# A change to a kernel

A Trainium2 kernel in Tile. Each change is traced through the code before it is run; then its result is given, and at the end why.

## The inputs

From the reference program:

~~~python
kernel_name = 'mk_flamingo_gated_d1_seqx_r8_6d6b5d'
~~~

The reference program's inputs, by name, type and shape:

~~~text
x: float32 [4, 256, 256]
ctx_1024: float32 [4, 256, 128]
g_xattn: float32 [1]
g_ffn: float32 [1]
L0_xattn_Wq: float32 [128, 128]
L0_xattn_bq: float32 [128]
L0_xattn_Wk: float32 [128, 128]
L0_xattn_bk: float32 [128]
L0_ffn_rw1: float32 [256, 128]
L0_ffn_rw2: float32 [128, 8]
L0_ffn_w1: float32 [8, 256, 1024]
L0_ffn_b1: float32 [8, 1024]
L0_ffn_w2: float32 [8, 1024, 256]
L0_ffn_b2: float32 [8, 256]
~~~

## The kernel

This version passes the check below.

~~~python
from contextlib import ExitStack
import concourse.bass as bass
import concourse.tile as tile
from concourse import mybir
from concourse._compat import with_exitstack
from concourse.bass import ts
F32 = mybir.dt.float32
I32 = mybir.dt.int32
AF = mybir.ActivationFunctionType
ALU = mybir.AluOpType
AX = mybir.AxisListType
EPS = 1e-5
@with_exitstack
def gated_xattn_moe_kernel(
    ctx: ExitStack,
    tc: tile.TileContext,
    x: bass.AP,
    ctxT: bass.AP,
    gates: bass.AP,
    wqT: bass.AP,
    wkT: bass.AP,
    bqk: bass.AP,
    rw1: bass.AP,
    rw2: bass.AP,
    w1: bass.AP,
    b1p: bass.AP,
    w2: bass.AP,
    b2: bass.AP,
    out: bass.AP,
):
    nc = tc.nc
    P = 128
    B, L, D = x.shape
    N = ctxT.shape[2]
    DQ = wqT.shape[1]
    R, E = rw2.shape
    I = w1.shape[2]
    T = B * L
    NT = T // P
    LT = L // P
    NN = N // P
    DC = D // P
    IC = I // P
    K = 2
    G = K * NT
    XS = (K * T - E) // P
    NS = E + XS
    SURE = (K * T) // P - E
    assert R == P and DQ == P and ctxT.shape[0] == P and L == N == D
    const = ctx.enter_context(tc.tile_pool(name="const", bufs=1))
    keep = ctx.enter_context(tc.tile_pool(name="keep", bufs=1))
    wpool = ctx.enter_context(tc.tile_pool(name="wpool", bufs=E))
    small = ctx.enter_context(tc.tile_pool(name="small", bufs=4))
    psum = ctx.enter_context(tc.tile_pool(name="psum", bufs=8, space=bass.MemoryType.PSUM))
    dram = ctx.enter_context(tc.tile_pool(name="dram", bufs=1, space=bass.MemoryType.DRAM))
    first = ExitStack()
    early = first.enter_context(tc.tile_pool(name="early", bufs=1))
    work = first.enter_context(tc.tile_pool(name="work", bufs=2))
    def bank(name):
        return psum.tile([P, 512], F32, tag="bank", name=name)
    rows = dram.tile([T, D], F32, name="rows")
    total = out.rearrange("b l d -> (b l) d")
    ctx_sb = early.tile([P, B, N], F32, name="ctx_sb")
    wq_sb = early.tile([P, DQ], F32, name="wq_sb")
    wk_sb = early.tile([P, DQ], F32, name="wk_sb")
    bqk_sb = const.tile([P, 2], F32, name="bqk_sb")
    tg = const.tile([P, 2], F32, name="tg")
    g_sb = const.tile([P, 2], F32, name="g_sb")
    rw1_sb = const.tile([P, DC, R], F32, name="rw1_sb")
    rw2_sb = const.tile([P, E], F32, name="rw2_sb")
    b1_sb = const.tile([P, E, IC], F32, name="b1_sb")
    acc = keep.tile([P, NT, D], F32, name="acc")
    gsum = keep.tile([P, E, D], F32, name="gsum")
    xv = x.rearrange("b (t p) d -> p (b t) d", p=P)
    nc.scalar.dma_start(out=wq_sb, in_=wqT)
    nc.scalar.dma_start(out=wk_sb, in_=wkT)
    for b in range(B):
        nc.sync.dma_start(out=ctx_sb[:, b, :], in_=ctxT[:, b, :])
        nc.scalar.dma_start(out=acc[:, b * LT : (b + 1) * LT, :], in_=xv[:, b * LT : (b + 1) * LT, :])
        if b == 0:
            nc.sync.dma_start(out=bqk_sb, in_=bqk)
    nc.scalar.dma_start(out=g_sb, in_=gates[0].partition_broadcast(P))
    nc.scalar.dma_start(out=rw1_sb, in_=rw1.rearrange("(c p) r -> p c r", p=P))
    nc.scalar.dma_start(out=rw2_sb, in_=rw2)
    nc.scalar.dma_start(out=b1_sb, in_=b1p)
    def weights(s, e):
        w1_sb = wpool.tile([P, DC, I], F32, tag="w1", name=f"w1_{s}")
        w2_sb = wpool.tile([P, IC, D], F32, tag="w2", name=f"w2_{s}")
        if isinstance(e, int):
            src1, src2 = w1[e], w2[e]
        else:
            src1, src2 = w1[bass.ds(e, 1)][0], w2[bass.ds(e, 1)][0]
        nc.sync.dma_start(out=w1_sb, in_=src1.rearrange("(c p) i -> p c i", p=P))
        nc.sync.dma_start(out=w2_sb, in_=src2.rearrange("(c p) d -> p c d", p=P))
        return w1_sb, w2_sb
    ones = const.tile([P, P], F32, name="ones")
    nc.vector.memset(ones, 1.0)
    halves = const.tile([P, 1], F32, name="halves")
    nc.vector.memset(halves, -0.5)
    def iota(shape, pattern, base, channel, name):
        t = const.tile(shape, F32, name=name)
        nc.gpsimd.iota(
            t, pattern=pattern, base=base, channel_multiplier=channel,
            allow_small_or_imprecise_dtypes=True,
        )
        return t
    row = iota([P, P], [[1, P]], 0, 0, "row")
    pid = iota([P, 1], [[0, 1]], 0, 1, "pid")
    ident = const.tile([P, P], F32, name="ident")
    nc.vector.tensor_scalar(ident, row, pid, None, ALU.is_equal)
    before = const.tile([P, P], F32, name="before")
    nc.vector.tensor_scalar(before, row, pid, None, ALU.is_gt)
    iota8 = iota([P, NT, E], [[0, NT], [1, E]], -E, 0, "iota8")
    slot_of = iota([P, G, NS], [[0, G], [1, NS]], 0, 0, "slot_of")
    token1 = iota([P, K, NT], [[0, K], [P, NT]], 1, 1, "token1")
    more = iota([P, E, E - 1], [[0, E], [P, E - 1]], P, 0, "more")
    extra = iota([P, XS, E], [[1, XS], [0, E]], 0, 0, "extra")
    jump = iota([P, E], [[-P, E]], (E - 1) * P, 0, "jump")
    apart = iota([P, 1], [[0, 1]], T + 1, 1, "apart")
    restart = const.tile([P, E, G], F32, name="restart")
    nc.vector.memset(restart, 1.0)
    nc.vector.memset(restart[:, :, 0:1], 0.0)
    nc.gpsimd.memset(gsum, 0.0)
    nc.scalar.activation(tg, g_sb, AF.Tanh)
    qT = early.tile([P, B * N], F32, name="qT")
    kT = early.tile([P, B * N], F32, name="kT")
    ctx_f = ctx_sb.rearrange("p b n -> p (b n)")
    def project(j):
        for dst, w, col in ((qT, wq_sb, 0), (kT, wk_sb, 1)):
            ps = bank(f"qk_{j}_{col}")
            nc.tensor.matmul(ps, lhsT=w, rhs=ctx_f[:, ts(j, 512)], start=True, stop=True)
            nc.scalar.activation(dst[:, ts(j, 512)], ps, AF.Identity, bias=bqk_sb[:, col : col + 1])
    def layernorm(b, name, xn):
        mv = small.tile([P, LT, 2], F32, tag="mv", name=f"mv_{name}")
        rstd = small.tile([P, LT], F32, tag="rstd", name=f"rstd_{name}")
        for t in range(LT):
            st = small.tile([P, 6], F32, tag="st", name=f"st_{name}_{t}")
            nc.vector.bn_stats(st, acc[:, b * LT + t, :])
            nc.vector.bn_aggr(mv[:, t, :], st)
        nc.vector.tensor_scalar(rstd, mv[:, :, 1], EPS, None, ALU.add)
        nc.gpsimd.tensor_tensor(rstd, rstd, halves.to_broadcast([P, LT]), ALU.pow)
        for t in range(LT):
            nc.vector.tensor_scalar(
                xn[:, t, :], acc[:, b * LT + t, :], mv[:, t, 0:1], rstd[:, t : t + 1], ALU.subtract, ALU.mult
            )
    def transposed(name, xn, dst):
        ps = bank(f"tr_{name}")
        for t in range(LT):
            for c in range(DC):
                nc.tensor.transpose(ps[:, c * L + t * P : c * L + (t + 1) * P], xn[:, t, ts(c, P)], ident)
        nc.scalar.copy(dst, ps.rearrange("p (c l) -> p c l", c=DC))
    rT = early.tile([P, T], F32, name="rT")
    atts, xnTs, pres = {}, {}, {}
    def scores(b):
        if (b * N) % 512 == 0:
            project(b * N // 512)
        en = bank(f"en_{b}")
        for m in range(NN):
            nc.tensor.matmul(
                en[:, ts(m, N)], lhsT=qT[:, b * N + m * P : b * N + (m + 1) * P],
                rhs=kT[:, ts(b, N)], start=True, stop=True,
            )
        nmax = small.tile([P, NN], F32, tag="nmax", name=f"nmax_{b}")
        nc.vector.tensor_reduce(
            nmax, en.rearrange("p (m n) -> p m n", m=NN), AX.X, ALU.max, negate=True
        )
        att = work.tile([P, NN, N], F32, tag="att", name=f"att_{b}")
        den = small.tile([P, NN], F32, tag="den", name=f"den_{b}")
        for m in range(NN):
            nc.scalar.activation(
                att[:, m, :], en[:, ts(m, N)], AF.Exp,
                bias=nmax[:, m : m + 1], accum_out=den[:, m : m + 1],
            )
        rden = small.tile([P, NN], F32, tag="rden", name=f"rden_{b}")
        nc.vector.reciprocal(rden, den)
        for m in range(NN):
            nc.vector.tensor_scalar(
                att[:, m, :], att[:, m, :], rden[:, m : m + 1], tg[:, 0:1], ALU.mult, ALU.mult
            )
        atts[b] = att
    def first_norm(b):
        xn = work.tile([P, LT, D], F32, tag="xn", name=f"xn_a{b}")
        layernorm(b, f"a{b}", xn)
        xnT = work.tile([P, NN, L], F32, tag="xnT", name=f"xnT_{b}")
        transposed(f"a{b}", xn, xnT)
        xnTs[b] = xnT
    def attend(b):
        att = atts.pop(b)
        pt = bank(f"pt_{b}")
        for m in range(NN):
            for n in range(NN):
                nc.tensor.transpose(
                    pt[:, n * N + m * P : n * N + (m + 1) * P], att[:, m, ts(n, P)], ident
                )
        attT = work.tile([P, NN, N], F32, tag="attT", name=f"attT_{b}")
        nc.scalar.copy(attT, pt.rearrange("p (n m) -> p n m", n=NN))
        po = bank(f"po_{b}")
        xnT = xnTs.pop(b)
        for t in range(LT):
            for n in range(NN):
                nc.tensor.matmul(
                    po[:, ts(t, N)], lhsT=xnT[:, n, ts(t, P)], rhs=attT[:, n, :],
                    start=(n == 0), stop=(n == NN - 1),
                )
        xb = acc[:, b * LT : (b + 1) * LT, :]
        nc.vector.tensor_tensor(xb, po.rearrange("p (t m) -> p t m", t=LT), xb, ALU.add)
        nc.sync.dma_start(
            out=total[b * L : (b + 1) * L, :].rearrange("(t p) d -> p t d", p=P), in_=xb
        )
    def second_norm(b):
        xn = work.tile([P, LT, D], F32, tag="xf", name=f"xn_f{b}")
        layernorm(b, f"f{b}", xn)
        nc.sync.dma_start(
            out=rows[b * L : (b + 1) * L, :].rearrange("(t p) d -> p t d", p=P), in_=xn
        )
        xT = work.tile([P, DC, L], F32, tag="xT", name=f"xT_{b}")
        transposed(f"f{b}", xn, xT)
        if b % 2 == 0:
            pres[b // 2] = bank(f"r_{b}")
        ps = pres[b // 2][:, ts(b % 2, L)]
        for c in range(DC):
            nc.tensor.matmul(
                ps, lhsT=rw1_sb[:, c, :], rhs=xT[:, c, :], start=(c == 0), stop=(c == DC - 1)
            )
    def logits(b):
        nc.scalar.activation(rT[:, ts(b, L)], pres[b // 2][:, ts(b % 2, L)], AF.Gelu)
        for t in range(b * LT, (b + 1) * LT):
            nc.tensor.matmul(lg[:, ts(t, E)], lhsT=rT[:, ts(t, P)], rhs=rw2_sb, start=True, stop=True)
    static = []
    scores(0)
    first_norm(0)
    scores(1)
    first_norm(1)
    attend(0)
    static.append(weights(0, 0))
    scores(2)
    first_norm(2)
    second_norm(0)
    attend(1)
    static.append(weights(1, 1))
    scores(3)
    first_norm(3)
    second_norm(1)
    attend(2)
    static.append(weights(2, 2))
    second_norm(2)
    attend(3)
    second_norm(3)
    lg = bank("lg")
    for b in range(B):
        logits(b)
    gb1 = const.tile([P, E, IC], F32, name="gb1")
    nc.scalar.activation(gb1, b1_sb, AF.Gelu)
    for e in range(3, E):
        static.append(weights(e, e))
    nc.sync.dma_start(out=gsum[0:1, :, :], in_=b2[None, :, :])
    def rt(name):
        return small.tile([P, NT, E], F32, tag=name, bufs=1, name=name)
    def col(name):
        return small.tile([P, NT, 1], F32, tag=name, bufs=1, name=name)
    def wide(a):
        return a.to_broadcast([P, NT, E])
    lgv = lg[:, 0 : NT * E].rearrange("p (t e) -> p t e", e=E)
    hot = keep.tile([P, E, K, NT], F32, name="hot")
    wgt = keep.tile([P, K, NT], F32, name="wgt")
    choice = keep.tile([P, K, NT], F32, name="choice")
    def top(k, left):
        mk, cand, ohk = col(f"m{k}"), rt(f"cand{k}"), rt(f"oh{k}")
        ik = choice[:, k, :].rearrange("p (t o) -> p t o", o=1)
        nc.vector.tensor_reduce(mk, left, AX.X, ALU.max)
        nc.vector.tensor_tensor(cand, left, wide(mk), ALU.is_equal)
        nc.vector.tensor_tensor(cand, cand, iota8, ALU.mult)
        nc.vector.tensor_reduce(ik, cand, AX.X, ALU.min)
        nc.vector.tensor_tensor(ohk, iota8, wide(ik), ALU.is_equal)
        return mk, ohk
    lmax, oh0 = top(0, lgv)
    prob = rt("prob")
    nc.vector.tensor_tensor(prob, lgv, wide(lmax), ALU.subtract)
    nc.scalar.activation(prob, prob, AF.Exp)
    left = rt("left")
    nc.vector.scalar_tensor_tensor(left, oh0, -2.0, prob, ALU.mult, ALU.add)
    p1, oh1 = top(1, left)
    for k, ohk in enumerate((oh0, oh1)):
        nc.vector.tensor_copy(hot[:, :, k, :], ohk.rearrange("p t e -> p e t"))
    hot_f = hot.rearrange("p e k t -> p e (k t)")
    hot_l = hot.rearrange("p e k t -> p (e k t)")
    cnt = small.tile([P, E], F32, tag="cnt", bufs=1, name="cnt")
    cntk = small.tile([P, E, K], F32, tag="cntk", bufs=1, name="cntk")
    nc.vector.tensor_reduce(cnt, hot_f, AX.X, ALU.add)
    pc = bank("pc")
    nc.tensor.matmul(pc[:, 0:E], lhsT=before, rhs=cnt, start=True, stop=True)
    nc.tensor.matmul(pc[:, E : 2 * E], lhsT=ones, rhs=cnt, start=True, stop=True)
    rank = early.tile([P, E, G], F32, name="rank")
    nc.vector.tensor_tensor_scan(
        rank.rearrange("p e g -> p (e g)"), restart.rearrange("p e g -> p (e g)"), hot_l, 0.0,
        ALU.mult, ALU.add,
    )
    nc.vector.tensor_reduce(cntk, hot, AX.X, ALU.add)
    nc.tensor.matmul(
        pc[:, 2 * E : 4 * E], lhsT=ones, rhs=cntk.rearrange("p e k -> p (e k)"), start=True, stop=True
    )
    act = small.tile([P, 2 * E], F32, tag="act", bufs=1, name="act")
    over = small.tile([P, E, E - 1], F32, tag="over", bufs=1, name="over")
    beyond = small.tile([P, E], F32, tag="beyond", bufs=1, name="beyond")
    upto = small.tile([P, E], F32, tag="upto", bufs=1, name="upto")
    leap = small.tile([P, E], F32, tag="leap", bufs=1, name="leap")
    nc.vector.tensor_tensor(
        over, pc[:, E : 2 * E].rearrange("p (e o) -> p e o", o=1).to_broadcast([P, E, E - 1]), more, ALU.is_gt
    )
    nc.vector.tensor_reduce(beyond, over, AX.X, ALU.add)
    nc.vector.tensor_tensor_scan(upto, ones[:, 0:E], beyond, 0.0, ALU.mult, ALU.add)
    nc.vector.tensor_tensor(leap, upto, beyond, ALU.subtract)
    nc.vector.scalar_tensor_tensor(leap, leap, float(P), jump, ALU.mult, ALU.add)
    def by_group(a):
        return a.rearrange("p (e o) -> p e o", o=1).to_broadcast([P, E, G])
    nc.vector.tensor_tensor(rank, rank, by_group(pc[:, 0:E]), ALU.add)
    far = early.tile([P, E, G], F32, name="far")
    nc.vector.scalar_tensor_tensor(
        far, rank, float(P), by_group(leap), ALU.is_gt, ALU.mult
    )
    nc.vector.tensor_tensor(far, far, rank, ALU.add)
    nc.vector.tensor_tensor(far, far, hot_f, ALU.mult)
    posf = small.tile([P, G], F32, tag="posf", bufs=1, name="posf")
    home = small.tile([P, G], F32, tag="home", bufs=1, name="home")
    pos = small.tile([P, G], I32, tag="pos", bufs=1, name="pos")
    q_of = small.tile([P, G], I32, tag="q_of", bufs=1, name="q_of")
    s_of = small.tile([P, G, 1], I32, tag="s_of", bufs=1, name="s_of")
    qf = small.tile([P, G], F32, tag="qf", bufs=1, name="qf")
    nc.vector.tensor_reduce(posf, far.rearrange("p e g -> p g e"), AX.X, ALU.add)
    nc.vector.tensor_scalar(
        home, choice.rearrange("p k t -> p (k t)"), float(P), float(E * P - 1), ALU.mult, ALU.add
    )
    nc.vector.tensor_tensor(pos, posf, home, ALU.add)
    nc.vector.tensor_scalar(
        s_of.rearrange("p g o -> p (g o)"), pos, P.bit_length() - 1, None, ALU.arith_shift_right
    )
    nc.vector.tensor_scalar(q_of, pos, P - 1, None, ALU.bitwise_and)
    nc.vector.tensor_copy(qf, q_of)
    nc.vector.tensor_scalar(act, pc[:, 2 * E : 4 * E], 0.5, None, ALU.is_gt)
    lsum = col("lsum")
    nc.vector.tensor_reduce(lsum, prob, AX.X, ALU.add)
    w0 = wgt[:, 0, :].rearrange("p (t o) -> p t o", o=1)
    w1v = wgt[:, 1, :].rearrange("p (t o) -> p t o", o=1)
    nc.vector.reciprocal(w0, lsum)
    nc.vector.tensor_scalar(w0, w0, tg[:, 1:2], None, ALU.mult)
    nc.vector.tensor_tensor(w1v, w0, p1, ALU.mult)
    put = early.tile([P, G, NS, 2], F32, name="put")
    pick = early.tile([P, G, NS], F32, name="pick")
    nc.vector.tensor_tensor(pick, slot_of, s_of.to_broadcast([P, G, NS]), ALU.is_equal)
    def by_slot(a):
        return a.rearrange("p k (t o) -> p (k t) o", o=1).to_broadcast([P, G, NS])
    nc.vector.tensor_tensor(put[:, :, :, 0], pick, by_slot(token1), ALU.mult)
    nc.vector.tensor_tensor(put[:, :, :, 1], pick, by_slot(wgt), ALU.mult)
    inv = bank("inv")
    for g in range(G):
        hq = work.tile([P, P], F32, tag="hq", bufs=4, name=f"hq_{g}")
        nc.vector.tensor_scalar(hq, row, qf[:, g : g + 1], None, ALU.is_equal)
        nc.tensor.matmul(
            inv[:, 0 : 2 * NS], lhsT=hq, rhs=put[:, g, :, :].rearrange("p s v -> p (s v)"),
            start=(g == 0), stop=(g == G - 1),
        )
    invv = inv[:, 0 : 2 * NS].rearrange("p (s v) -> p s v", v=2)
    take = keep.tile([P, NS], I32, name="take")
    give = keep.tile([P, NS], I32, name="give")
    padf = small.tile([P, NS], F32, tag="padf", bufs=1, name="padf")
    share = keep.tile([P, NS], F32, name="share")
    nc.vector.tensor_scalar(take, invv[:, :, 0], -1.0, 0.0, ALU.add, ALU.max)
    nc.vector.tensor_scalar(padf, invv[:, :, 0], 0.0, apart, ALU.is_equal, ALU.mult)
    nc.vector.scalar_tensor_tensor(give, invv[:, :, 0], -1.0, padf, ALU.add, ALU.add)
    nc.vector.tensor_copy(share, invv[:, :, 1])
    past = small.tile([1, XS, E], F32, tag="past", bufs=1, name="past")
    whof = small.tile([1, XS], F32, tag="whof", bufs=1, name="whof")
    who = keep.tile([1, XS + 1], I32, name="who")
    nc.vector.tensor_tensor(
        past, extra[0:1], upto[0:1, :].rearrange("p (o e) -> p o e", o=1).to_broadcast([1, XS, E]), ALU.is_ge
    )
    nc.vector.tensor_reduce(whof, past, AX.X, ALU.add)
    nc.vector.tensor_scalar(who[:, 0:XS], whof, float(E - 1), None, ALU.min)
    nc.vector.tensor_copy(who[:, XS : XS + 1], upto[0:1, E - 1 : E])
    first.close()
    slotp = ctx.enter_context(tc.tile_pool(name="slotp", bufs=3))
    def gather(s):
        xg = slotp.tile([P, D], F32, tag="xg", name=f"xg_{s}")
        nc.gpsimd.indirect_dma_start(
            out=xg, out_offset=None, in_=rows[:, :],
            in_offset=bass.IndirectOffsetOnAxis(ap=take[:, s : s + 1], axis=0),
        )
        ps = bank(f"xt_{s}")
        for c in range(DC):
            nc.tensor.transpose(ps[:, ts(c, P)], xg[:, ts(c, P)], ident)
        xs = slotp.tile([P, DC, P], F32, tag="xs", name=f"xs_{s}")
        nc.vector.tensor_copy(xs, ps[:, 0:D].rearrange("p (c l) -> p c l", c=DC))
        return xs
    def first_layer(s, w1_sb, bias, gbias, xs):
        hT = slotp.tile([P, IC, P], F32, tag="hT", name=f"hT_{s}")
        for h in range(2):
            ps = bank(f"h_{s}_{h}")
            for i in range(IC // 2):
                ch = h * (IC // 2) + i
                for c in range(DC):
                    nc.tensor.matmul(
                        ps[:, ts(i, P)], lhsT=w1_sb[:, c, ts(ch, P)], rhs=xs[:, c, :],
                        start=(c == 0), stop=(c == DC - 1),
                    )
                nc.scalar.activation(hT[:, ch, :], ps[:, ts(i, P)], AF.Gelu, bias=bias[:, ch : ch + 1])
            half = hT[:, h * (IC // 2) : (h + 1) * (IC // 2), :]
            nc.vector.tensor_tensor(
                half, half,
                gbias[:, h * (IC // 2) : (h + 1) * (IC // 2)].rearrange("p (i o) -> p i o", o=1)
                .to_broadcast([P, IC // 2, P]), ALU.subtract,
            )
        return hT
    def second_layer(s, w2_sb, hT):
        ps = bank(f"y_{s}")
        for i in range(IC):
            nc.tensor.matmul(ps[:, 0:D], lhsT=hT[:, i, :], rhs=w2_sb[:, i, :], start=(i == 0), stop=(i == IC - 1))
        ys = slotp.tile([P, D], F32, tag="ys", name=f"ys_{s}")
        nc.vector.tensor_scalar(ys, ps[:, 0:D], share[:, s : s + 1], None, ALU.mult)
        nc.gpsimd.indirect_dma_start(
            out=total[:, :], out_offset=bass.IndirectOffsetOnAxis(ap=give[:, s : s + 1], axis=0),
            in_=ys, in_offset=None, compute_op=ALU.add, bounds_check=T - 1, oob_is_err=False,
        )
    def bias_path(e):
        w2_sb = static[e][1]
        for c in range(IC):
            nc.vector.scalar_tensor_tensor(
                gsum[:, e, :], w2_sb[:, c, :], gb1[:, e, c : c + 1], gsum[:, e, :], ALU.mult, ALU.add
            )
    def constant_terms():
        both = keep.tile([P, K, D], F32, name="both")
        for k in range(K):
            for e in range(E):
                a = act[:, e * K + k : e * K + k + 1]
                if e == 0:
                    nc.vector.tensor_scalar(both[:, k, :], gsum[:, e, :], a, None, ALU.mult)
                else:
                    nc.vector.scalar_tensor_tensor(both[:, k, :], gsum[:, e, :], a, both[:, k, :], ALU.mult, ALU.add)
        ps = bank("cst")
        nc.tensor.matmul(ps, lhsT=ones, rhs=both.rearrange("p k d -> p (k d)"), start=True, stop=True)
        sums = keep.tile([P, K, D], F32, name="sums")
        nc.vector.tensor_copy(sums, ps.rearrange("p (k d) -> p k d", k=K))
        for t in range(NT):
            nc.vector.tensor_scalar(acc[:, t, :], sums[:, 0, :], wgt[:, 0, t : t + 1], None, ALU.mult)
            nc.vector.scalar_tensor_tensor(
                acc[:, t, :], sums[:, 1, :], wgt[:, 1, t : t + 1], acc[:, t, :], ALU.mult, ALU.add
            )
        nc.gpsimd.dma_start(
            out=total[0:T, :].rearrange("(t p) d -> p t d", p=P), in_=acc, accum_op=ALU.add
        )
    def dynamic(s):
        e = nc.sync.value_load(who[0:1, s - E : s - E + 1], min_val=0, max_val=E - 1)
        w1_sb, w2_sb = weights(s, e)
        bs = slotp.tile([P, IC], F32, tag="bs", name=f"bs_{s}")
        nc.sync.dma_start(out=bs, in_=b1p[:, bass.ds(e, 1), :].rearrange("p o i -> p (o i)"))
        gbs = slotp.tile([P, IC], F32, tag="gbs", name=f"gbs_{s}")
        nc.scalar.activation(gbs, bs, AF.Gelu)
        return w1_sb, w2_sb, bs, gbs
    pending = None
    for s in range(E + SURE):
        if s < E:
            w1_sb, w2_sb = static[s]
            bs, gbs = b1_sb[:, s, :], gb1[:, s, :]
        else:
            w1_sb, w2_sb, bs, gbs = dynamic(s)
        xs = gather(s)
        hT = first_layer(s, w1_sb, bs, gbs, xs)
        if pending is not None:
            second_layer(*pending)
        pending = (s, w2_sb, hT)
        if s < E:
            bias_path(s)
        if s == E + 2:
            constant_terms()
    second_layer(*pending)
    used = nc.values_load(who[0:1, XS : XS + 1], min_val=0, max_val=XS)
    for s in range(E + SURE, NS):
        w1_sb, w2_sb, bs, gbs = dynamic(s)
        xs = gather(s)
        with tc.If(used > s - E):
            hT = first_layer(s, w1_sb, bs, gbs, xs)
            second_layer(s, w2_sb, hT)
def kernel(**inputs):
    import numpy as np
    import concourse.bacc as bacc
    from concourse.bass_utils import run_bass_kernel_spmd
    a = {k: np.asarray(v) for k, v in inputs.items()}
    E, I = a["L0_ffn_b1"].shape
    laid_out = {
        "x": a["x"],
        "ctxT": a["ctx_1024"].transpose(2, 0, 1),
        "gates": np.concatenate([a["g_xattn"], a["g_ffn"]]).reshape(1, 2),
        "wqT": a["L0_xattn_Wq"].T,
        "wkT": a["L0_xattn_Wk"].T,
        "bqk": np.stack([a["L0_xattn_bq"], a["L0_xattn_bk"]], axis=1),
        "rw1": a["L0_ffn_rw1"],
        "rw2": a["L0_ffn_rw2"],
        "w1": a["L0_ffn_w1"],
        "b1p": a["L0_ffn_b1"].reshape(E, I // 128, 128).transpose(2, 0, 1),
        "w2": a["L0_ffn_w2"],
        "b2": a["L0_ffn_b2"],
    }
    nc = bacc.Bacc("TRN2", target_bir_lowering=False, num_devices=1)
    arrays, args = {}, []
    for name, v in laid_out.items():
        v = np.ascontiguousarray(v)
        arrays[f"in_{name}"] = v
        args.append(nc.dram_tensor(f"in_{name}", v.shape, mybir.dt.from_np(v.dtype), kind="ExternalInput").ap())
    args.append(nc.dram_tensor("out_0", a["x"].shape, F32, kind="ExternalOutput").ap())
    with tile.TileContext(nc) as tc:
        gated_xattn_moe_kernel(tc, *args)
    r = run_bass_kernel_spmd(nc, [arrays], core_ids=[0])
    return r.results[0]["out_0"]
~~~

## The check

Each version is built for the chip and then run in the instruction-level simulator with its race detector on. The run must end, and the outputs must be finite and agree with the reference within bounds. A version can fail by a data race, a semaphore race, a deadlock, NaN or inf, wrong values, a read of memory that it has not written, or a refusal by the build. The simulator fills memory that was never written with NaN and refuses most reads of bytes that still belong to an earlier tile. Tile gives a tile its slot at its first write; tiles of one tag take their slots in the order in which the code first writes them, while other ready work may be reordered; a deadlock over slots is found when the kernel is built.

## Change 1, to the kernel above

~~~diff
--- before.py
+++ after.py
@@ -51,11 +51,11 @@
     keep = ctx.enter_context(tc.tile_pool(name="keep", bufs=1))
     wpool = ctx.enter_context(tc.tile_pool(name="wpool", bufs=E))
     small = ctx.enter_context(tc.tile_pool(name="small", bufs=4))
-    psum = ctx.enter_context(tc.tile_pool(name="psum", bufs=8, space=bass.MemoryType.PSUM))
     dram = ctx.enter_context(tc.tile_pool(name="dram", bufs=1, space=bass.MemoryType.DRAM))
     first = ExitStack()
     early = first.enter_context(tc.tile_pool(name="early", bufs=1))
     work = first.enter_context(tc.tile_pool(name="work", bufs=2))
+    psum = first.enter_context(tc.tile_pool(name="psum", bufs=8, space=bass.MemoryType.PSUM))
     def bank(name):
         return psum.tile([P, 512], F32, tag="bank", name=name)
     rows = dram.tile([T, D], F32, name="rows")
@@ -83,16 +83,22 @@
     nc.scalar.dma_start(out=rw1_sb, in_=rw1.rearrange("(c p) r -> p c r", p=P))
     nc.scalar.dma_start(out=rw2_sb, in_=rw2)
     nc.scalar.dma_start(out=b1_sb, in_=b1p)
-    def weights(s, e):
-        w1_sb = wpool.tile([P, DC, I], F32, tag="w1", name=f"w1_{s}")
-        w2_sb = wpool.tile([P, IC, D], F32, tag="w2", name=f"w2_{s}")
+    def room(s):
+        return (
+            wpool.tile([P, DC, I], F32, tag="w1", name=f"w1_{s}"),
+            wpool.tile([P, IC, D], F32, tag="w2", name=f"w2_{s}"),
+        )
+    def fill(tiles, e):
         if isinstance(e, int):
             src1, src2 = w1[e], w2[e]
         else:
             src1, src2 = w1[bass.ds(e, 1)][0], w2[bass.ds(e, 1)][0]
-        nc.sync.dma_start(out=w1_sb, in_=src1.rearrange("(c p) i -> p c i", p=P))
-        nc.sync.dma_start(out=w2_sb, in_=src2.rearrange("(c p) d -> p c d", p=P))
-        return w1_sb, w2_sb
+        nc.sync.dma_start(out=tiles[0], in_=src1.rearrange("(c p) i -> p c i", p=P))
+        nc.sync.dma_start(out=tiles[1], in_=src2.rearrange("(c p) d -> p c d", p=P))
+    def weights(s, e):
+        tiles = room(s)
+        fill(tiles, e)
+        return tiles
     ones = const.tile([P, P], F32, name="ones")
     nc.vector.memset(ones, 1.0)
     halves = const.tile([P, 1], F32, name="halves")
@@ -368,66 +374,97 @@
     nc.vector.tensor_scalar(padf, invv[:, :, 0], 0.0, apart, ALU.is_equal, ALU.mult)
     nc.vector.scalar_tensor_tensor(give, invv[:, :, 0], -1.0, padf, ALU.add, ALU.add)
     nc.vector.tensor_copy(share, invv[:, :, 1])
-    past = small.tile([1, XS, E], F32, tag="past", bufs=1, name="past")
+    past = keep.tile([P, XS, E + 1], F32, name="past")
     whof = small.tile([1, XS], F32, tag="whof", bufs=1, name="whof")
     who = keep.tile([1, XS + 1], I32, name="who")
+    nc.vector.memset(past[:, :, 0:1], 1.0)
     nc.vector.tensor_tensor(
-        past, extra[0:1], upto[0:1, :].rearrange("p (o e) -> p o e", o=1).to_broadcast([1, XS, E]), ALU.is_ge
-    )
-    nc.vector.tensor_reduce(whof, past, AX.X, ALU.add)
+        past[:, :, 1:], extra, upto.rearrange("p (o e) -> p o e", o=1).to_broadcast([P, XS, E]), ALU.is_ge
+    )
+    nc.vector.tensor_reduce(whof, past[0:1, :, 1:], AX.X, ALU.add)
     nc.vector.tensor_scalar(who[:, 0:XS], whof, float(E - 1), None, ALU.min)
     nc.vector.tensor_copy(who[:, XS : XS + 1], upto[0:1, E - 1 : E])
     first.close()
     slotp = ctx.enter_context(tc.tile_pool(name="slotp", bufs=3))
+    ps_x = ctx.enter_context(tc.tile_pool(name="ps_x", bufs=2, space=bass.MemoryType.PSUM))
+    ps_h = ctx.enter_context(tc.tile_pool(name="ps_h", bufs=4, space=bass.MemoryType.PSUM))
+    ps_y = ctx.enter_context(tc.tile_pool(name="ps_y", bufs=2, space=bass.MemoryType.PSUM))
+    bsel = slotp.tile([P, XS, IC], F32, tag="bsel", bufs=1, name="bsel")
+    gbsel = slotp.tile([P, XS, IC], F32, tag="gbsel", bufs=1, name="gbsel")
+    def biases():
+        sel = slotp.tile([P, XS, E], F32, tag="sel", bufs=1, name="sel")
+        nc.vector.tensor_tensor(sel, past[:, :, 0:E], past[:, :, 1:], ALU.subtract)
+        for dst, src in ((bsel, b1_sb), (gbsel, gb1)):
+            each = slotp.tile([P, XS, IC, E], F32, tag="each", bufs=1, name="each")
+            for s in range(XS):
+                nc.vector.tensor_tensor(
+                    each[:, s, :, :], src.rearrange("p e i -> p i e"),
+                    sel[:, s, :].rearrange("p (o e) -> p o e", o=1).to_broadcast([P, IC, E]), ALU.mult,
+                )
+            nc.vector.tensor_reduce(dst, each, AX.X, ALU.add)
+    xgs, xss, slot_w = {}, {}, {}
     def gather(s):
-        xg = slotp.tile([P, D], F32, tag="xg", name=f"xg_{s}")
+        if s >= NS:
+            return
+        xg = slotp.tile([P, D], F32, tag="xg", bufs=4, name=f"xg_{s}")
         nc.gpsimd.indirect_dma_start(
             out=xg, out_offset=None, in_=rows[:, :],
             in_offset=bass.IndirectOffsetOnAxis(ap=take[:, s : s + 1], axis=0),
         )
-        ps = bank(f"xt_{s}")
+        xgs[s] = xg
+    def turn(s):
+        if s >= NS:
+            return
+        xg = xgs.pop(s)
+        ps = ps_x.tile([P, 512], F32, tag="xt", name=f"xt_{s}")
         for c in range(DC):
             nc.tensor.transpose(ps[:, ts(c, P)], xg[:, ts(c, P)], ident)
         xs = slotp.tile([P, DC, P], F32, tag="xs", name=f"xs_{s}")
         nc.vector.tensor_copy(xs, ps[:, 0:D].rearrange("p (c l) -> p c l", c=DC))
-        return xs
-    def first_layer(s, w1_sb, bias, gbias, xs):
+        xss[s] = xs
+    def first_layer(s):
+        w1_sb = slot_w[s][0]
+        xs = xss.pop(s)
+        if s < E:
+            bias, gbias = b1_sb[:, s, :], gb1[:, s, :]
+        else:
+            bias, gbias = bsel[:, s - E, :], gbsel[:, s - E, :]
         hT = slotp.tile([P, IC, P], F32, tag="hT", name=f"hT_{s}")
-        for h in range(2):
-            ps = bank(f"h_{s}_{h}")
-            for i in range(IC // 2):
-                ch = h * (IC // 2) + i
-                for c in range(DC):
-                    nc.tensor.matmul(
-                        ps[:, ts(i, P)], lhsT=w1_sb[:, c, ts(ch, P)], rhs=xs[:, c, :],
-                        start=(c == 0), stop=(c == DC - 1),
-                    )
-                nc.scalar.activation(hT[:, ch, :], ps[:, ts(i, P)], AF.Gelu, bias=bias[:, ch : ch + 1])
-            half = hT[:, h * (IC // 2) : (h + 1) * (IC // 2), :]
-            nc.vector.tensor_tensor(
-                half, half,
-                gbias[:, h * (IC // 2) : (h + 1) * (IC // 2)].rearrange("p (i o) -> p i o", o=1)
-                .to_broadcast([P, IC // 2, P]), ALU.subtract,
-            )
+        for ch in range(IC):
+            ps = ps_h.tile([P, 512], F32, tag="h", name=f"h_{s}_{ch}")
+            for c in range(DC):
+                nc.tensor.matmul(
+                    ps[:, 0:P], lhsT=w1_sb[:, c, ts(ch, P)], rhs=xs[:, c, :],
+                    start=(c == 0), stop=(c == DC - 1),
+                )
+            nc.scalar.activation(hT[:, ch, :], ps[:, 0:P], AF.Gelu, bias=bias[:, ch : ch + 1])
+            if ch % 4 == 3:
+                part = slice(ch - 3, ch + 1)
+                nc.vector.tensor_tensor(
+                    hT[:, part, :], hT[:, part, :],
+                    gbias[:, part].rearrange("p (i o) -> p i o", o=1).to_broadcast([P, 4, P]), ALU.subtract,
+                )
         return hT
-    def second_layer(s, w2_sb, hT):
-        ps = bank(f"y_{s}")
+    def second_layer(s, hT):
+        w2_sb = slot_w[s][1]
+        ps = ps_y.tile([P, 512], F32, tag="y", name=f"y_{s}")
         for i in range(IC):
             nc.tensor.matmul(ps[:, 0:D], lhsT=hT[:, i, :], rhs=w2_sb[:, i, :], start=(i == 0), stop=(i == IC - 1))
         ys = slotp.tile([P, D], F32, tag="ys", name=f"ys_{s}")
         nc.vector.tensor_scalar(ys, ps[:, 0:D], share[:, s : s + 1], None, ALU.mult)
         nc.gpsimd.indirect_dma_start(
-            out=total[:, :], out_offset=bass.IndirectOffsetOnAxis(ap=give[:, s : s + 1], axis=0),
+            out=total, out_offset=bass.IndirectOffsetOnAxis(ap=give[:, s : s + 1], axis=0),
             in_=ys, in_offset=None, compute_op=ALU.add, bounds_check=T - 1, oob_is_err=False,
         )
     def bias_path(e):
-        w2_sb = static[e][1]
+        w2_sb = slot_w[e][1]
         for c in range(IC):
             nc.vector.scalar_tensor_tensor(
                 gsum[:, e, :], w2_sb[:, c, :], gb1[:, e, c : c + 1], gsum[:, e, :], ALU.mult, ALU.add
             )
-    def constant_terms():
-        both = keep.tile([P, K, D], F32, name="both")
+    sums = slotp.tile([P, K, D], F32, tag="sums", bufs=1, name="sums")
+    def constant_sums():
+        both = slotp.tile([P, K, D], F32, tag="both", bufs=1, name="both")
         for k in range(K):
             for e in range(E):
                 a = act[:, e * K + k : e * K + k + 1]
@@ -435,50 +472,65 @@
                     nc.vector.tensor_scalar(both[:, k, :], gsum[:, e, :], a, None, ALU.mult)
                 else:
                     nc.vector.scalar_tensor_tensor(both[:, k, :], gsum[:, e, :], a, both[:, k, :], ALU.mult, ALU.add)
-        ps = bank("cst")
+        ps = ps_y.tile([P, 512], F32, tag="y", name="cst")
         nc.tensor.matmul(ps, lhsT=ones, rhs=both.rearrange("p k d -> p (k d)"), start=True, stop=True)
-        sums = keep.tile([P, K, D], F32, name="sums")
         nc.vector.tensor_copy(sums, ps.rearrange("p (k d) -> p k d", k=K))
-        for t in range(NT):
-            nc.vector.tensor_scalar(acc[:, t, :], sums[:, 0, :], wgt[:, 0, t : t + 1], None, ALU.mult)
-            nc.vector.scalar_tensor_tensor(
-                acc[:, t, :], sums[:, 1, :], wgt[:, 1, t : t + 1], acc[:, t, :], ALU.mult, ALU.add
-            )
-        nc.gpsimd.dma_start(
-            out=total[0:T, :].rearrange("(t p) d -> p t d", p=P), in_=acc, accum_op=ALU.add
-        )
-    def dynamic(s):
-        e = nc.sync.value_load(who[0:1, s - E : s - E + 1], min_val=0, max_val=E - 1)
-        w1_sb, w2_sb = weights(s, e)
-        bs = slotp.tile([P, IC], F32, tag="bs", name=f"bs_{s}")
-        nc.sync.dma_start(out=bs, in_=b1p[:, bass.ds(e, 1), :].rearrange("p o i -> p (o i)"))
-        gbs = slotp.tile([P, IC], F32, tag="gbs", name=f"gbs_{s}")
-        nc.scalar.activation(gbs, bs, AF.Gelu)
-        return w1_sb, w2_sb, bs, gbs
+    def constant_rows(t):
+        nc.vector.tensor_scalar(acc[:, t, :], sums[:, 0, :], wgt[:, 0, t : t + 1], None, ALU.mult)
+        nc.vector.scalar_tensor_tensor(
+            acc[:, t, :], sums[:, 1, :], wgt[:, 1, t : t + 1], acc[:, t, :], ALU.mult, ALU.add
+        )
+        nc.gpsimd.dma_start(out=total[ts(t, P), :], in_=acc[:, t, :], accum_op=ALU.add)
+    def expert(s):
+        return nc.sync.value_load(who[0:1, s - E : s - E + 1], min_val=0, max_val=E - 1)
+    for s in range(E):
+        slot_w[s] = static[s]
+    FIX = E + SURE
+    gather(0)
+    gather(1)
+    turn(0)
     pending = None
-    for s in range(E + SURE):
-        if s < E:
-            w1_sb, w2_sb = static[s]
-            bs, gbs = b1_sb[:, s, :], gb1[:, s, :]
-        else:
-            w1_sb, w2_sb, bs, gbs = dynamic(s)
-        xs = gather(s)
-        hT = first_layer(s, w1_sb, bs, gbs, xs)
+    for s in range(FIX):
+        gather(s + 2)
+        if s > 0:
+            turn(s + 1)
+        if s >= E:
+            slot_w[s] = weights(s, expert(s))
+        if s == FIX - 1:
+            slot_w[FIX] = weights(FIX, expert(FIX))
+            slot_w[FIX + 1] = weights(FIX + 1, expert(FIX + 1))
+        hT = first_layer(s)
         if pending is not None:
             second_layer(*pending)
-        pending = (s, w2_sb, hT)
+        pending = (s, hT)
+        if s == 0:
+            turn(1)
         if s < E:
             bias_path(s)
-        if s == E + 2:
-            constant_terms()
-    second_layer(*pending)
+        if s == 2:
+            biases()
+        if s == E:
+            constant_sums()
+        if s >= E:
+            constant_rows(s - E)
     used = nc.values_load(who[0:1, XS : XS + 1], min_val=0, max_val=XS)
-    for s in range(E + SURE, NS):
-        w1_sb, w2_sb, bs, gbs = dynamic(s)
-        xs = gather(s)
-        with tc.If(used > s - E):
-            hT = first_layer(s, w1_sb, bs, gbs, xs)
-            second_layer(s, w2_sb, hT)
+    def rest(s, pending):
+        if s == NS:
+            second_layer(*pending)
+            return
+        with tc.If(used > s - E) as more_slots:
+            if s + 2 < NS:
+                slot_w[s + 2] = room(s + 2)
+                with tc.If(used > s + 2 - E):
+                    fill(slot_w[s + 2], expert(s + 2))
+            gather(s + 2)
+            turn(s + 1)
+            hT = first_layer(s)
+            second_layer(*pending)
+            rest(s + 1, (s, hT))
+        with more_slots.Else():
+            second_layer(*pending)
+    rest(FIX, pending)
 def kernel(**inputs):
     import numpy as np
     import concourse.bacc as bacc
~~~

### Trace

1. The hunks in order.
 - `psum` moves from `ctx` into `first`, entered last, with 8 banks.
 - `weights` splits into `room` (tags w1 and w2, `bufs=E`) and `fill` (SP DMAs).
 - `past` becomes `keep` [P, XS, E+1], its column 0 set to 1.0. `whof` reads partition 0 of it.
 - After `first.close()`, the pools `ps_x` 2, `ps_h` 4 and `ps_y` 2 open, together with `bsel`, `gbsel`, `sel` and `each`.
 - `gather` is split into `gather` (xg, 4 slots) and `turn` (xs, 3 slots). `first_layer` uses one bank per chunk (hT, 3 slots), and `second_layer` uses tag y.
 - The constant terms are split into `constant_sums` and `constant_rows(t)`.
 - The main loop is software-pipelined. The tail becomes recursive `rest` with `tc.If` / `Else`.

2. Sizes. `transposed` fills `c * L` up to 512 with L == D, so L = D = N = 256, DC = 2, LT = 2 and NN = 2. `scores(0..3)` gives B = 4, T = 1024, NT = 8 and G = 16. `ch % 4 == 3` beside the old half-bank split fits IC = 8. E is taken as 8: XS = 2040 // 128 = 15, NS = 23, SURE = 8, FIX = 16. `constant_rows(s - E)` then runs t = 0..7, which covers NT = 8 exactly.

3. PSUM. Is any `bank` tile used after `first.close()`? The last reads are `share` and `act`, both before the close. `cst` now comes from `ps_y`. The new pools hold 2 + 4 + 2 = 8 banks, the full PSUM by the Trainium skill's PSUM page. `cst` is 512 fp32, one bank. Each h tile has its own bank with one group of DC = 2 matmuls (start at c == 0), so no group clears another's bits. Closed.

4. SBUF. The first phase loses `both` and `sums` from `keep` (4096 bytes) and gains about 540. The second phase holds xg 4 KiB, xs 3, hT 12, ys 3, `each` 3.75, `sums` and `both` 4, and `bsel`, `gbsel` and `sel` about 1.4, roughly 31 KiB. This lies over `early` and `work`, which held about 48 KiB. The peak falls. Closed.

5. `biases`. For extra slot j, `past[:, j, e+1]` = (j >= upto[e]). `upto` does not decrease, so `past[..e] - past[..e+1]` is 1 only for the e with upto[e-1] <= j < upto[e]. That equals `whof`. Is `upto` valid on all partitions? It comes from `pc[:, E:2E]` with lhsT=`ones`, equal on every partition, and `extra` is iota with channel 0 on all of them. Column 0 is written by the memset. For j >= upto[E-1] the selection is zero, but those slots are guarded by `used > s - E`. Shapes: `each[:, s]` is [P, 8, 8], and the reduce over e gives [P, 15, 8] = `bsel`. All operands are in SBUF and fp32. Closed: the writes at s == 2 precede the use at s = 8. The `each` tag has one slot, and its second tile waits for the first reduce.

6. Main loop. Before the loop: gather 0, gather 1, turn 0. s = 0: gather 2, layer 0, turn 1, bias 0. s = 1: gather 3, turn 2, layer 1, second layer 0. s = 8: gather 10, turn 9, weights 8 into slot 0; w2_0's readers were second layer 0 and `bias_path(0)`, both earlier. s = 15: gather 17, turn 16, weights 15, 16 and 17; the last two displace 8 and 9, whose readers finished by s = 10. xs_16 needs the slot of xs_13, already read. hT_15 takes the slot of hT_12, read by second layer 12 at s = 13. No cycle here.

7. Constant terms. `constant_sums` runs at s == 8, after `bias_path(7)`. `acc[:, t, :]` was last read by `layernorm` and the DMA to `total`. Each accumulating DMA overlaps scatter-adds on `total`. The Trainium skill's DMA page warns that an accumulate beside another access of the same bytes loses writes unless the semaphore is waited on. Here both go through the tracked `total` AP, and the dependency tracker supplies those waits. Closed.

8. Tail, control flow. `rest(16, (15, hT_15))`: the If for used > 8 holds `room(18)`, a fill if used > 10, gather 18, turn 17, layer 16, second layer 15 and `rest(17, (16, hT_16))`. The Else holds second layer 15. w1_18 is read in the If body of `rest(18)`, entered only if used > 10, the same condition as its fill. At s = 21 and s = 22, `s + 2 < NS` is false, `gather` returns, and `turn(23)` returns. `rest(23)` finishes with second layer 22. On a real path every value is written before it is read. The Else directly follows its If each time.

9. Tail, slots. When may the slot of hT_15 be given back? Its accessors are layer 15, `second_layer(*pending)` inside the If, and the same call inside `with more_slots.Else():`. The release of a tile depends on all its accessors, and the Else stands after the whole If body, including every nested `rest`. An If is scheduled as one discrete unit. So hT_15 stays held while `rest(17)`, `rest(18)` and deeper are placed.

10. Counting tag hT, `bufs=3`. Entering the body of `rest(16)`, hT_15 is held; hT_13 and hT_14 are free, their second layers having been issued at s = 14 and s = 15. Layer 16 writes hT_16 into one free slot, and hT_16 is read by `rest(17)` in both branches. Layer 17 writes hT_17 into the other, and it is read by both branches of `rest(18)`. Layer 18, inside `rest(18)`, needs a fourth tile. hT_15 waits for the Else of `rest(16)`, hT_16 for the Else of `rest(17)`, and hT_17 for the Else of `rest(18)`. All three Elses follow the Ifs that contain layer 18's first write. The write waits for a release and the release waits for a read behind that write: a cycle over slots.

11. Could exclusive branches break the cycle? At run time the If path has done second layer 15 before layer 18, so the memory is free in fact. A release that waits on all accessors in traced order does not use that exclusivity. If slots were instead rotated regardless, the Else read of hT_15 would be traced after hT_18 took its bytes, which is also no clean build. A release made separately per branch would save the kernel; no printed line shows one.

12. The other tail tags by the same count. w2_15 to w2_21 are held to their Elses, and w2_22 is read in `rest(23)`: 8 tiles in `bufs=E` = 8, exactly enough. w1, xg and xs are read only on the If side, so their releases can happen there. y and ys are local to each branch. The expert ids in `who` and the SP `value_load` of them stay inside 0..7. Only hT falls short: eight tiles, 15 to 22, for three slots.

13. Forecast. The arithmetic, PSUM split, bias selection and main pipeline all close. The fault met first is the slot cycle on tag hT at hT_18 in nested `rest`. It is independent of input data and found while the kernel is built. The remaining doubt is whether slot release treats the two branches separately.

Verdict before the run: it deadlocks (chance of passing: 24 in 100).

### Result

The version deadlocked.

~~~text
DeadlockException: Deadlock detected!
Tile xg_19_1941 (needed by I-1926, BassTileConditionalBlock from kernel.py::521) is waiting for a slot of tag 'xg' of pool 'slotp' (bufs=4); only 2 of that tag's slots are held (by xg_17_1739, xg_18_1868), but this control-flow block can't start until as many are free as its body uses.
If the tiles on a line above must be live at the same time, raise bufs= for their tag or give some of them another tag.
  line 561, in kernel: with tile.TileContext(nc) as tc:
~~~

## Trying a fix

Steps 9 to 12 found a slot cycle in nested `rest` but placed it on hT and let xg release on the If side. The message names xg_19, first written in `rest(17)`. Its line 521 is `with tc.If(used > s - E) as more_slots:`. Of `bufs=4`, xg_17 and xg_18 are held. xg_17 was written before `rest(16)`; its only read, `turn(17)`, lies in that body, so its slot evidently stays held while the enclosing block runs. xg_18 is still to be read by `turn(18)`. Two slots are left, while the body of `rest(17)` with its nested bodies writes xg_19 to xg_22, four tiles. The recursion in the change set this off. Tiles crossing a block boundary pile up the same way in xs and hT. Holding all eight hT would take 32 KiB beside 128 KiB of weights, so the blocks should follow one another and finish their hT inside.

~~~diff
--- before.py
+++ after.py
@@ -515,21 +515,15 @@
             constant_rows(s - E)
     used = nc.values_load(who[0:1, XS : XS + 1], min_val=0, max_val=XS)
-    def rest(s, pending):
-        if s == NS:
-            second_layer(*pending)
-            return
-        with tc.If(used > s - E) as more_slots:
-            if s + 2 < NS:
-                slot_w[s + 2] = room(s + 2)
-                with tc.If(used > s + 2 - E):
-                    fill(slot_w[s + 2], expert(s + 2))
-            gather(s + 2)
-            turn(s + 1)
+    second_layer(*pending)
+    for s in range(FIX, NS):
+        if s + 2 < NS:
+            slot_w[s + 2] = room(s + 2)
+            with tc.If(used > s + 2 - E):
+                fill(slot_w[s + 2], expert(s + 2))
+        gather(s + 2)
+        turn(s + 1)
+        with tc.If(used > s - E):
             hT = first_layer(s)
-            second_layer(*pending)
-            rest(s + 1, (s, hT))
-        with more_slots.Else():
-            second_layer(*pending)
-    rest(FIX, pending)
+            second_layer(s, hT)
 def kernel(**inputs):
     import numpy as np
~~~

No compute block now contains a later slot's block. Each uses one hT, one ys and one y tile; xg and xs are written outside, with at most two xs waiting. Pool totals stay unchanged, and loads and gathers still run two slots ahead. The remaining risks are the weight tiles first written inside a separate conditional fill and read in a later block, and eight h tiles passing through four banks inside one block. Chance of passing: 73 in 100.

The patched version passed the check.

The run confirms that unnested blocks remove the deadlock; the patched version was not run on a chip. The conditional fill and the passage of eight h tiles through four banks inside one block passed too, though neither was tested alone. The patch cures the fault. It gives up pairing layer s with second layer s - 1 in the tail. Raising `bufs=` for xg would be another place, but xs and hT also cross the nested blocks.

## Why change 1 failed

The rule that decides the case comes from the message: a control-flow block "can't start until as many are free as its body uses". The slots have to be there before the body runs, so a release inside the body comes too late to let it start.

Before the change, the tail was a flat loop. Each slot's If held only `first_layer` and `second_layer`, and the gather stood outside it.

On a chip. The build stops while the instructions are being ordered, so no program exists and nothing reaches a chip.

The trace in hindsight. The deadlock was forecast, but by another tag. Step 9 decided it: an If is one unit, and tiles stay held while nested bodies are placed.

Step 12 is false in "Only hT falls short". Its reason for `xg`, "so their releases can happen there", fails for `xg_17`: the message lists it as held when `rest(17)` is to start, although `turn(17)` stands before it.

Step 13 is false in "The fault met first is the slot cycle on tag hT at hT_18". The `hT` cycle of step 10 is neither confirmed nor refuted: no run reached it. NS, and with it the number of nested blocks, rests on E = 8 from step 2.

How the count is made is not fully shown. The patched version passes eight `h` tiles through `bufs=4` in one body, so it is not a plain sum of tiles. Once the body has started, tiles released within it can share slots.

To carry over. When a change nests conditional blocks or recurses inside an If, count for every tag the tiles used anywhere in the body, nested blocks included, up to the tag's `bufs`. Compare that with the slots free at the block's start plus those that tiles used in the body already hold, and count as held every earlier tile whose last reader sits inside the block. Count also a tile written before an enclosing block and read earlier in it: the message lists `xg_17` as held, although `turn(17)` stands before `rest(17)`.
